# A change to a kernel

A Trainium2 kernel in raw Bass. Each change is traced through the code before it is run; then its result is given, and at the end why.

## The inputs

The reference program's inputs, by name, type and shape:

~~~text
x: float32 [625, 768]
src: int32 [20000]
dst: int32 [20000]
L0_gnn_W1s: float32 [768, 768]
L0_gnn_b1s: float32 [768]
L0_gnn_W1d: float32 [768, 768]
L0_gnn_b1d: float32 [768]
L0_gnn_attn1: float32 [8, 96]
L0_gnn_ln1_w: float32 [768]
L0_gnn_ln1_b: float32 [768]
L0_gnn_Wos: float32 [768, 768]
L0_gnn_bos: float32 [768]
L0_gnn_Wod: float32 [768, 768]
L0_gnn_bod: float32 [768]
L0_gnn_attno: float32 [1, 768]
L0_gnn_lno_w: float32 [768]
L0_gnn_lno_b: float32 [768]
L0_ffn_gate_w: float32 [768, 16]
L0_ffn_gate_b: float32 [16]
L0_ffn_fc1_w: float32 [16, 768, 1536]
L0_ffn_fc1_b: float32 [16, 1536]
L0_ffn_ln_w: float32 [16, 1536]
L0_ffn_ln_b: float32 [16, 1536]
L0_ffn_fc2_w: float32 [16, 1536, 768]
L0_ffn_fc2_b: float32 [16, 768]
~~~

## The kernel

This version passes the check below. Parts that the changes do not touch are left out, as marked.

~~~python
import concourse.bass as bass
from concourse import mybir
from contextlib import ExitStack, contextmanager
F32 = mybir.dt.float32
F16 = mybir.dt.float16
I32 = mybir.dt.int32
ALU = mybir.AluOpType
ACT = mybir.ActivationFunctionType
AX = mybir.AxisListType
N, D, E_GNN = 625, 768, 20000
P, T = 125, 5
ET = E_GNN // P
KD = D // 128
HALF = D // 2
SLOPE, EPS = 0.2, 1e-5
ABSENT = -1e30
TRASH = N * N
G = 8
LAG_B, LAG_S = 2, 5
X, FF = 16, 1536
TOP = 3
KF = FF // 128
S = 128
SHARED = (N + S - 1) // S
MAXT = SHARED + (N * TOP + X * (S - 1)) // S
MINT = SHARED + (N * TOP + S - 1) // S
# ... lines 27 to 44 left out
def gnn_moe(nc, a, out):
    top = ExitStack()
    with top:
        def sb(name, shape, dt=F32, ctx=top):
            return ctx.enter_context(nc.sbuf_tensor(name, shape, dt))
        def dram(name, shape, dt=F32):
            return nc.dram_tensor(name, shape, dt, kind="Internal").ap()
        bank = [top.enter_context(nc.psum_tensor(f"bank{i}", [128, 512], F32)) for i in range(8)]
        x_rows = sb("x_rows", [P, T, D])
        ident = sb("ident", [128, 128])
        eps = sb("eps", [128, 1])
        before = sb("before", [P, P])
        ones = sb("ones", [P, P])
        slot_out = dram("slot_out", (NTAB * S, D))
        gnn = ExitStack()
        with gnn:
            graph_layers(nc, a, gnn, sb, dram, bank, x_rows, ident, eps, before, ones, slot_out)
        moe = ExitStack()
        with moe:
            mixture(nc, a, out, moe, sb, dram, bank, x_rows, ident, eps, before, ones, slot_out)
def row_stats(nc, chain, src, width, stats, mv):
    parts = width // (384 if width == D else 512)
    step = width // parts
    for c in range(parts):
        last = nc.vector.bn_stats(stats[:, c, :], src[:, c * step:(c + 1) * step])
        if c < parts - 1:
            last.then_inc(chain.sem, 1)
            chain.n += 1
    chain(last)
    chain(nc.vector.bn_aggr(mv, stats[:, 0:parts, :].rearrange("p c s -> p (c s)")))
def graph_layers(nc, a, gnn, sb, dram, bank, x_rows, ident, eps, before, ones, slot_out):
    def gb(name, shape, dt=F32):
        return sb(name, shape, dt, gnn)
    xn = gb("xn", [P, T, D])
    fs = gb("fs", [P, T, D])
    counts = gb("counts", [P, T, N])
    edge_idx = gb("edge_idx", [P, ET, 3], I32)
    end_f = gb("end_f", [P, 2, ET])
    src_iota = gb("src_iota", [P, N], F16)
    weights = gb("weights", [128, 2, KD, D])
    vecs = gb("vecs", [P, 5, D])
    attn_s = gb("attn_s", [P, 2, D])
    mv = gb("mv", [P, T, 2])
    stats = gb("stats", [P, 2, 6])
    std = gb("std", [P, T])
    rstd = gb("rstd", [P, T])
# ... lines 91 to 95 left out
    logit_tab = [dram(f"logit_tab{k}", (N * N + P, heads[k])) for k in range(2)]
    fs_tab = [dram(f"fs_tab{k}", (N, D + heads[k])) for k in range(2)]
    fd_tab = [dram(f"fd_tab{k}", (N, D + heads[k])) for k in range(2)]
    with stage(nc) as (prep, sem):
        absent = sb("absent", [128, N * 8], F32, prep)
# ... lines 101 to 112 left out
        with nc.Block() as block:
            @block.sync
            def _(sp):
                sp.dma_start(x_rows[:], a["x"].rearrange("(t p) d -> p t d", p=P)).then_inc(x_in, 16)
                sp.wait_ge(absent_ok, 1)
                tab0 = logit_tab[0][0:N * N, :].rearrange("(t p s) h -> t p (s h)", t=T, p=P)
                for t in range(T):
                    sp.dma_start(tab0[t], absent[0:P, :]).then_inc(tab_set, 16)
                sp.dma_start(logit_tab[1][0:N * N, :].rearrange("(p s) h -> p (s h)", p=P),
                             absent[0:P, 0:N * T]).then_inc(tab_set, 16)
                row = MINT * S
                blocks = 0
                while row < NTAB * S:
                    per = min(6, (NTAB * S - row) // 128)
                    sp.dma_start(slot_out[row:row + 128 * per, :].rearrange("(p r) d -> p (r d)", p=128),
                                 absent[:, 0:per * D]).then_inc(tab_set, 16)
# ... lines 129 to 132 left out
            def _(pool):
                nc.gpsimd.memset(absent[:], ABSENT).then_inc(absent_ok, 1)
                link = Chain(pool, pool_chain)
                link(nc.gpsimd.memset(ident[:], 0.0))
                link(nc.gpsimd.affine_select(out=ident[:], in_=ident[:], compare_op=ALU.not_equal, fill=1.0,
# ... lines 138 to 146 left out
                nc.gpsimd.iota(src_iota[:], pattern=[[1, N]], base=0, channel_multiplier=0,
                               allow_small_or_imprecise_dtypes=True).then_inc(const_ok, 1)
            @block.scalar
            def _(act):
# ... lines 151 to 154 left out
                nc.scalar.activation(std[:], mv[:, :, 1], ACT.Sqrt, bias=eps[0:P, :]).then_inc(prep_act, 1)
            @block.vector
            def _(dve):
# ... lines 158 to 161 left out
                link(nc.vector.scalar_tensor_tensor(out=key[:], in0=end_f[:, 1, :], scalar=float(N),
                                                    in1=end_f[:, 0, :], op0=ALU.mult, op1=ALU.add))
                dve.wait_ge(x_in, 16)
                for t in range(T):
                    row_stats(nc, link, x_rows[:, t, :], D, stats, mv[:, t, :])
# ... lines 167 to 169 left out
                link(nc.vector.reciprocal(rstd[:], std[:]))
                for t in range(T):
                    link(nc.vector.tensor_scalar(xn[:, t, :], x_rows[:, t, :], mv[:, t, 0:1], rstd[:, t:t + 1],
                                                 ALU.subtract, ALU.mult))
                with dve.Fori(0, ET // 8) as g:
# ... lines 175 to 177 left out
                    for b in range(2):
                        dve.wait_ge(keys_turned, 2 * g + b + 1)
                        for u in range(4):
                            last = nc.vector.scalar_tensor_tensor(
                                out=junk[:, u, :], in0=bank[b][0:P, u * P:(u + 1) * P],
                                scalar=key_col[:, b, u:u + 1], in1=later[:], op0=ALU.is_equal, op1=ALU.mult,
                                accum_out=repeats[:, bass.ds(g * 8 + 4 * b + u, 1)])
                            last.then_inc(keys_read, 1)
                            dve.wait_ge(keys_read, g * 8 + 4 * b + u + 1)
                link(nc.vector.tensor_scalar(repeats[:], repeats[:], 1.0, None, ALU.min))
                link(nc.vector.tensor_scalar(tmp[:], key[:], -1.0, trash[:, 0:1], ALU.mult, ALU.add))
                link(nc.vector.tensor_tensor(tmp[:], tmp[:], repeats[:], ALU.mult))
                link(nc.vector.tensor_tensor(tmp[:], tmp[:], key[:], ALU.add))
                link(nc.vector.tensor_copy(edge_idx[:, :, 2], tmp[:]))
            @block.tensor
            def _(pe):
                pe.wait_ge(const_ok, 1)
                with pe.Fori(0, ET // 8) as g:
                    for b in range(2):
                        pe.wait_ge(cols_ok, 2 * g + b + 1)
                        pe.wait_ge(keys_read, g * 8)
                        for u in range(4):
                            last = nc.tensor.transpose(bank[b][0:P, u * P:(u + 1) * P],
                                                       key_col[:, b, u:u + 1].to_broadcast([P, P]),
                                                       ident[0:P, 0:P])
                        last.then_inc(keys_turned, 1)
    for k in range(2):
        H = heads[k]
        HD = D // H
        Ws, Wd, bs, bd, attn, ln_w, ln_b = inputs(k)
        with stage(nc) as (project, sem):
            xT = sb(f"xT{k}", [128, KD, N], F32, project)
            table_rows = sb(f"table_rows{k}", [P, 4, D + H], F32, project)
            prod = sb(f"prod{k}", [P, D], F32, project)
            w_in = [sem(f"w_in{k}{c}") for c in range(2)]
            vec_in, turned, xT_ok = sem(f"vec_in{k}"), sem(f"turned{k}"), sem(f"xT_ok{k}")
            proj_ok, proj_read = sem(f"proj_ok{k}"), sem(f"proj_read{k}")
            tab_row_ok, tab_out, pchain = sem(f"tab_row_ok{k}"), [sem(f"tab_out{k}{u}") for u in range(4)], sem(f"pchain{k}")
            with nc.Block() as block:
                @block.sync
                def _(sp):
                    for c, w in enumerate((Ws, Wd)):
                        sp.dma_start(weights[:, c], w.rearrange("(k p) n -> p k n", p=128)).then_inc(w_in[c], 16)
                    for n in range(2 * T):
                        t, c = divmod(n, 2)
# ... lines 223 to 228 left out
                def _(act):
                    for c, v in enumerate((bs, bd, attn, ln_w, ln_b)):
                        flat = v if len(v.shape) == 1 else v.rearrange("h d -> (h d)")
                        act.dma_start(vecs[:, c, :], flat.partition_broadcast(P)).then_inc(vec_in, 16)
                    for n in range(2 * T):
                        act.wait_ge(turned, n + 1)
                        t, h = divmod(n, 2)
                        nc.scalar.copy(xT[:, 3 * h:3 * h + 3, t * P:(t + 1) * P],
                                       bank[4 + n % 4][:, 0:3 * P].rearrange("p (k n) -> p k n", k=3)).then_inc(xT_ok, 1)
                @block.tensor
                def _(pe):
                    for n in range(2 * T):
                        t, h = divmod(n, 2)
                        if n >= 4:
                            pe.wait_ge(xT_ok, n - 3)
                        for u in range(3):
                            c = 3 * h + u
                            last = nc.tensor.transpose(bank[4 + n % 4][:, u * P:(u + 1) * P],
                                                       xn[:, t, c * 128:(c + 1) * 128], ident[0:P, 0:P])
                        last.then_inc(turned, 1)
                    for n in range(2 * T):
                        t, c = divmod(n, 2)
# ... lines 251 to 254 left out
                        for h in range(2):
                            for kk in range(KD):
                                last = nc.tensor.matmul(bank[2 * (n % 2) + h][0:P, 0:HALF],
                                                        xT[:, kk, t * P:(t + 1) * P],
                                                        weights[:, c, kk, h * HALF:(h + 1) * HALF],
                                                        start=(kk == 0), stop=(kk == KD - 1))
                        last.then_inc(proj_ok, 1)
                @block.vector
                def _(dve):
                    link = Chain(dve, pchain)
                    dve.wait_ge(vec_in, 16 * 5)
                    link(nc.vector.tensor_scalar(attn_s[:, 0, :], vecs[:, 2, :], SLOPE, None, ALU.mult))
                    link(nc.vector.tensor_scalar(attn_s[:, 1, :], vecs[:, 2, :], 1.0 - SLOPE, None, ALU.mult))
                    for n in range(2 * T):
                        t, c = divmod(n, 2)
# ... lines 270 to 272 left out
                        for h in range(2):
                            last = nc.vector.tensor_tensor(table_rows[:, n % 4, h * HALF:(h + 1) * HALF],
                                                           bank[2 * (n % 2) + h][0:P, 0:HALF],
                                                           vecs[:, c, h * HALF:(h + 1) * HALF], ALU.add)
                            if h == 0:
                                link(last)
                        last.then_inc(proj_read, 1)
                        dve.wait_ge(proj_read, n + 1)
                        row = table_rows[:, n % 4, 0:D]
                        if c == 0:
                            link(nc.vector.tensor_copy(fs[:, t, :], row))
                        link(nc.vector.tensor_tensor(prod[:], row, attn_s[:, 0, :], ALU.mult))
                        nc.vector.tensor_reduce(table_rows[:, n % 4, D:D + H],
                                                prod[:].rearrange("p (h d) -> p h d", h=H),
                                                AX.X, ALU.add).then_inc(tab_row_ok, 1)
                        dve.wait_ge(tab_row_ok, n + 1)
        with stage(nc) as (edges, sem):
            z = sb(f"z{k}", [P, G, D + H], F32, edges)
            logit = sb(f"logit{k}", [P, G, H], F32, edges)
            idx = sb(f"idx{k}", [P, G, 3], I32, edges)
            relu = sb(f"relu{k}", [P, 2, D], F32, edges)
            part = sb(f"part{k}", [P, 2, H], F32, edges)
# ... lines 295 to 298 left out
            if k == 0:
                hot = sb("hot", [P, 2, 2, N], F16, edges)
                hot_ok, counted = sem("hot_ok"), sem("counted")
                REST = N - 512
            with nc.Block() as block:
                @block.gpsimd
                def _(pool):
# ... lines 306 to 317 left out
                    def add_destination(u, g):
                        pool.wait_ge(src_in[u], g * 16 + 16)
                        nc.gpsimd.sem_inc(go, 1)
                        nc.gpsimd.indirect_dma_start(
                            z[:, u, :], None, fd_tab[k],
                            bass.IndirectOffsetOnAxis(ap=idx[:, u, 1:2], axis=0),
                            compute_op=ALU.add).then_inc(sum_in[u], 16)
                    def scatter(u, n):
                        pool.wait_ge(logit_ok, n + 1)
                        pool.wait_ge(scattered, n * 16)
                        nc.gpsimd.sem_inc(go, 1)
                        nc.gpsimd.indirect_dma_start(
                            logit_tab[k], bass.IndirectOffsetOnAxis(ap=idx[:, u, 2:3], axis=0),
                            logit[:, u, :], None).then_inc(scattered, 16)
                    for u in range(G):
                        gather_source(u, u, 0, False)
                        if u >= LAG_B:
                            add_destination(u - LAG_B, 0)
                        if u >= LAG_S:
                            scatter(u - LAG_S, u - LAG_S)
                    with pool.Fori(1, ET // G) as g:
                        for u in range(G):
                            gather_source(u, g * G + u, g, True)
                            if u >= LAG_B:
                                add_destination(u - LAG_B, g)
                            else:
                                add_destination(u - LAG_B + G, g - 1)
                            scatter((u - LAG_S) % G, g * G + u - LAG_S)
                    for u in range(LAG_B):
                        add_destination(G - LAG_B + u, ET // G - 1)
                    for u in range(LAG_S):
                        scatter(G - LAG_S + u, ET - LAG_S + u)
                    pool.wait_ge(scattered, 16 * ET)
                @block.vector
                def _(dve):
                    def reduce_tile(u, n, g, again):
                        b = u % 2
                        if k == 0:
                            if again or u >= 2:
                                dve.wait_ge(counted, n - 1)
                            for c in range(2):
                                nc.vector.tensor_scalar(hot[:, b, c, :], src_iota[:], end_f[:, c, bass.ds(n, 1)],
                                                        None, ALU.is_equal).then_inc(hot_ok, 1)
                        dve.wait_ge(sum_in[u], g * 16 + 16)
                        if again:
                            dve.wait_ge(scattered, (n + 1 - G) * 16)
                        if H == 1:
                            nc.vector.scalar_tensor_tensor(out=relu[:, b, :], in0=z[:, u, 0:D], scalar=0.0,
                                                           in1=attn_s[:, 1, :], op0=ALU.max, op1=ALU.mult,
                                                           accum_out=part[:, b, :]).then_inc(part_ok, 1)
                        else:
                            nc.vector.scalar_tensor_tensor(out=relu[:, b, :], in0=z[:, u, 0:D], scalar=0.0,
                                                           in1=attn_s[:, 1, :], op0=ALU.max,
                                                           op1=ALU.mult).then_inc(relu_ok, 1)
                            dve.wait_ge(relu_ok, n + 1)
                            nc.vector.tensor_reduce(part[:, b, :], relu[:, b, :].rearrange("p (h d) -> p h d", h=H),
                                                    AX.X, ALU.add).then_inc(part_ok, 1)
                        dve.wait_ge(part_ok, n + 1)
                        nc.vector.tensor_tensor(logit[:, u, :], part[:, b, :], z[:, u, D:D + H],
                                                ALU.add).then_inc(logit_ok, 1)
                    for u in range(G):
                        reduce_tile(u, u, 0, False)
                    with dve.Fori(1, ET // G) as g:
                        for u in range(G):
                            reduce_tile(u, g * G + u, g, True)
                    if k == 0:
                        dve.wait_ge(counted, ET)
                        for t in range(T):
                            nc.vector.tensor_copy(counts[:, t, 0:512], bank[t][0:P, :])
                            nc.vector.tensor_copy(counts[:, t, 512:N],
                                                  bank[5 + t // 4][0:P, (t % 4) * REST:(t % 4 + 1) * REST])
                if k == 0:
                    @block.tensor
                    def _(pe):
                        def count_tile(u, n, first, final):
                            pe.wait_ge(hot_ok, 2 * n + 2)
                            for t in range(T):
                                dst_hot = hot[:, u % 2, 1, t * P:(t + 1) * P]
                                nc.tensor.matmul(bank[t][0:P, :], dst_hot, hot[:, u % 2, 0, 0:512],
                                                 start=first, stop=final, skip_group_check=True)
                                last = nc.tensor.matmul(
                                    bank[5 + t // 4][0:P, (t % 4) * REST:(t % 4 + 1) * REST], dst_hot,
                                    hot[:, u % 2, 0, 512:N], start=first and t % 4 == 0, stop=final,
                                    skip_group_check=True)
                            last.then_inc(counted, 1)
                        for u in range(G):
                            count_tile(u, u, u == 0, False)
                        with pe.Fori(1, ET // G) as g:
# ... lines 406 to 425 stand in the diff
                    tab = logit_tab[k][0:N * N, :].rearrange("(t p s) h -> t p (s h)", t=T, p=P)
                    for t in range(T):
                        if t >= 2:
                            sp.wait_ge(exp_ok, (t - 1) * H)
# ... lines 430 to 528 stand in the diff
    gate_w, gate_b, fc1_w, fc1_b, ln_w, ln_b, fc2_w, fc2_b = (
        a["L0_ffn_" + n] for n in ("gate_w", "gate_b", "fc1_w", "fc1_b", "ln_w", "ln_b", "fc2_w", "fc2_b"))
    token_rows = dram("token_rows", (N, D))
    slot_token = dram("slot_token", (NTAB * S, 1), I32)
    topv = mb("topv", [P, TOP, T])
    slot_i = mb("slot_i", [P, TOP * T], I32)
    tile_expert = mb("tile_expert", [1, NTAB], I32)
    last_tile = mb("last_tile", [1, 1], I32)
    with stage(nc) as (route, sem):
        def rb(name, shape, dt=F32):
            return sb(name, shape, dt, route)
        xf = rb("xf", [P, T, D])
        xfT = rb("xfT", [128, KD, N])
        gw = rb("gw", [128, KD, X])
        gbias = rb("gbias", [P, X])
        mv, stats = rb("r_mv", [P, T, 2]), rb("r_stats", [P, 2, 6])
        std, rstd = rb("r_std", [P, T]), rb("r_rstd", [P, T])
        pr = rb("pr", [P, T, X])
        m = rb("m", [P, T])
        eq = rb("eq", [P, T, X])
        chosen = rb("chosen", [P, TOP, T, X])
        sel = rb("sel", [P, T, X])
        pos = rb("pos", [P, T, X])
        total = rb("total", [P, X])
        tiles = rb("tiles", [P, X])
        more = rb("more", [P, X])
        ends = rb("tile_ends", [P, X])
        one_x = rb("one_x", [P, X])
        iota_x = rb("iota_x", [P, X])
        iota_j = rb("iota_j", [1, NTAB])
        at_or_past = rb("at_or_past", [1, NTAB, X])
        expert_f = rb("expert_f", [1, NTAB])
        slot_f = rb("slot_f", [P, TOP, T])
        token_id = rb("token_id", [P, T], I32)
        first_f = rb("first_f", [NTAB, S])
        row_is_shared = rb("row_is_shared", [NTAB, S])
        first_i = rb("first_i", [NTAB, S], I32)
        g_in, r_chain, r_var, r_std, xf_ok, x_out = (sem(s) for s in ("g_in", "r_chain", "r_var", "r_std_ok", "xf_ok", "x_out"))
        r_turned, xfT_ok, score_ok, sel_ok, pos_ok, exp_in, exp_out, r_const, r_pool = (
            sem(s) for s in ("r_turned", "xfT_ok", "score_ok", "sel_ok", "pos_ok", "exp_in", "exp_out", "r_const", "r_pool"))
        first_ok, first_out, slots_ok, slot_out_ok = (sem(s) for s in ("first_ok", "first_out", "slots_ok", "slot_out_ok"))
        with nc.Block() as block:
            @block.sync
            def _(sp):
                sp.dma_start(gw[:], gate_w.rearrange("(k p) e -> p k e", p=128)).then_inc(g_in, 16)
                sp.dma_start(gbias[:], gate_b.partition_broadcast(P)).then_inc(g_in, 16)
                sp.wait_ge(first_ok, 1)
                sp.dma_start(slot_token.rearrange("(j s) o -> j (s o)", s=S), first_i[:]).then_inc(first_out, 16)
                sp.wait_ge(xf_ok, T)
                sp.dma_start(token_rows.rearrange("(t p) d -> p t d", p=P), xf[:]).then_inc(x_out, 16)
                sp.wait_ge(x_out, 16)
            @block.gpsimd
            def _(pool):
                link = Chain(pool, r_pool)
                link(nc.gpsimd.iota(iota_x[:], pattern=[[1, X]], base=0, channel_multiplier=0,
                                    allow_small_or_imprecise_dtypes=True))
                link(nc.gpsimd.iota(iota_j[:], pattern=[[1, NTAB]], base=0, channel_multiplier=0,
                                    allow_small_or_imprecise_dtypes=True))
                link(nc.gpsimd.iota(token_id[:], pattern=[[P, T]], base=0, channel_multiplier=1))
                link(nc.gpsimd.iota(first_f[:], pattern=[[1, S]], base=0, channel_multiplier=S,
                                    allow_small_or_imprecise_dtypes=True))
                link(nc.gpsimd.memset(one_x[:], 1.0))
                nc.gpsimd.memset(row_is_shared[:], 1.0).then_inc(r_const, 1)
                pool.wait_ge(first_out, 16)
                pool.wait_ge(slots_ok, 1)
                for n in range(TOP * T):
                    if n:
                        pool.wait_ge(slot_out_ok, 16 * n)
                    nc.gpsimd.indirect_dma_start(
                        slot_token, bass.IndirectOffsetOnAxis(ap=slot_i[:, n:n + 1], axis=0),
                        token_id[:, n % T:n % T + 1], None).then_inc(slot_out_ok, 16)
                pool.wait_ge(slot_out_ok, 16 * TOP * T)
            @block.scalar
            def _(act):
                act.wait_ge(r_var, 1)
                nc.scalar.activation(std[:], mv[:, :, 1], ACT.Sqrt, bias=eps[0:P, :]).then_inc(r_std, 1)
                for n in range(2 * T):
                    t, h = divmod(n, 2)
                    act.wait_ge(r_turned, n + 1)
                    nc.scalar.copy(xfT[:, 3 * h:3 * h + 3, t * P:(t + 1) * P],
                                   bank[n % 4][:, 0:3 * P].rearrange("p (k n) -> p k n", k=3)).then_inc(xfT_ok, 1)
                act.wait_ge(exp_in, 1)
                nc.scalar.activation(pr[:], pr[:], ACT.Exp).then_inc(exp_out, 1)
            @block.tensor
            def _(pe):
                for n in range(2 * T):
                    t, h = divmod(n, 2)
# ... lines 616 to 618 left out
                    for u in range(3):
                        c = 3 * h + u
                        last = nc.tensor.transpose(bank[n % 4][:, u * P:(u + 1) * P],
                                                   xf[:, t, c * 128:(c + 1) * 128], ident[0:P, 0:P])
                    last.then_inc(r_turned, 1)
                pe.wait_ge(g_in, 32)
                for t in range(T):
                    pe.wait_ge(xfT_ok, 2 * t + 2)
                    for c in range(KD):
                        last = nc.tensor.matmul(bank[4][0:P, t * X:(t + 1) * X], xfT[:, c, t * P:(t + 1) * P],
                                                gw[:, c, :], start=(c == 0), stop=(c == KD - 1))
                last.then_inc(score_ok, 1)
                pe.wait_ge(sel_ok, 1)
                for t in range(T):
                    for c in range(t + 1):
                        last = nc.tensor.matmul(bank[5][0:P, t * X:(t + 1) * X], before[:] if c == t else ones[:],
                                                sel[:, c, :], start=(c == 0), stop=(c == t))
                for c in range(T):
                    last = nc.tensor.matmul(bank[6][0:P, 0:X], ones[:], sel[:, c, :], start=(c == 0), stop=(c == T - 1))
                last.then_inc(pos_ok, 1)
            @block.vector
            def _(dve):
                link = Chain(dve, r_chain)
                for t in range(T):
                    row_stats(nc, link, x_rows[:, t, :], D, stats, mv[:, t, :])
                nc.vector.tensor_copy(stats[:, 0, :], stats[:, 1, :]).then_inc(r_var, 1)
                dve.wait_ge(r_var, 1)
                dve.wait_ge(r_std, 1)
                link(nc.vector.reciprocal(rstd[:], std[:]))
                for t in range(T):
                    nc.vector.tensor_scalar(xf[:, t, :], x_rows[:, t, :], mv[:, t, 0:1], rstd[:, t:t + 1],
                                            ALU.subtract, ALU.mult).then_inc(xf_ok, 1)
                dve.wait_ge(r_const, 1)
                link(nc.vector.tensor_scalar(row_is_shared[:], first_f[:], float(SHARED * S), None, ALU.is_lt))
                link(nc.vector.tensor_scalar(first_f[:], first_f[:], float(N - 1), None, ALU.min))
                link(nc.vector.tensor_tensor(first_f[:], first_f[:], row_is_shared[:], ALU.mult))
# ... lines 655 to 657 left out
                link(nc.vector.tensor_tensor(pr[:], bank[4][0:P, 0:T * X].rearrange("p (t e) -> p t e", t=T),
                                             gbias[:].unsqueeze(1).to_broadcast([P, T, X]), ALU.add))
# ... lines 660 to 664 left out
                link(nc.vector.tensor_reduce(m[:], pr[:], AX.X, ALU.add))
                link(nc.vector.reciprocal(m[:], m[:]))
                link(nc.vector.tensor_tensor(pr[:], pr[:], m[:].unsqueeze(2).to_broadcast([P, T, X]), ALU.mult))
                for c in range(TOP):
# ... lines 669 to 671 left out
                    link(nc.vector.tensor_scalar(eq[:], eq[:], float(X), None, ALU.mult))
                    link(nc.vector.tensor_tensor(eq[:], eq[:], iota_x[:].unsqueeze(1).to_broadcast([P, T, X]), ALU.add))
# ... lines 674 to 676 left out
                    link(nc.vector.scalar_tensor_tensor(out=pr[:], in0=chosen[:, c], scalar=-4.0, in1=pr[:],
                                                        op0=ALU.mult, op1=ALU.add))
                link(nc.vector.tensor_tensor(sel[:], chosen[:, 0], chosen[:, 1], ALU.add))
                nc.vector.tensor_tensor(sel[:], sel[:], chosen[:, 2], ALU.add).then_inc(sel_ok, 1)
                dve.wait_ge(pos_ok, 1)
                link(nc.vector.tensor_copy(total[:], bank[6][0:P, 0:X]))
                link(nc.vector.tensor_scalar(tiles[:], total[:], 0.0, None, ALU.is_gt))
                for c in range(1, SHARED):
                    link(nc.vector.tensor_scalar(more[:], total[:], float(c * S), None, ALU.is_gt))
                    link(nc.vector.tensor_tensor(tiles[:], tiles[:], more[:], ALU.add))
                link(nc.vector.tensor_tensor_scan(ends[:], one_x[:], tiles[:], float(SHARED), ALU.mult, ALU.add))
                link(nc.vector.tensor_tensor(more[:], ends[:], tiles[:], ALU.subtract))
                link(nc.vector.tensor_scalar(more[:], more[:], float(S), None, ALU.mult))
                link(nc.vector.tensor_tensor(pos[:], bank[5][0:P, 0:T * X].rearrange("p (t e) -> p t e", t=T),
                                             more[:].unsqueeze(1).to_broadcast([P, T, X]), ALU.add))
                for c in range(TOP):
                    link(nc.vector.tensor_tensor(eq[:], chosen[:, c], pos[:], ALU.mult))
                    link(nc.vector.tensor_reduce(slot_f[:, c, :], eq[:], AX.X, ALU.add))
# ... lines 695 to 697 left out
                link(nc.vector.tensor_reduce(expert_f[:], at_or_past[:], AX.X, ALU.add))
                link(nc.vector.tensor_scalar(expert_f[:], expert_f[:], float(X - 1), None, ALU.min))
                link(nc.vector.tensor_copy(tile_expert[:], expert_f[:]))
                link(nc.vector.tensor_scalar(last_tile[:], ends[0:1, X - 1:X], -1.0, None, ALU.add))
    with stage(nc) as (ff, sem):
# ... lines 703 to 705 left out
        w2 = fb("w2", [128, KF, D])
        xg = fb("xg", [S, D])
# ... lines 708 to 712 left out
        y = fb("y", [S, D])
        row1 = fb("row1", [1, 3 * FF])
        row2 = fb("row2", [1, D])
        all1 = fb("all1", [S, 3 * FF])
        all2 = fb("all2", [S, D])
        mv, stats = fb("e_mv", [S, 2]), fb("e_stats", [S, 3, 6])
        std, rstd = fb("e_std", [S, 1]), fb("e_rstd", [S, 1])
# ... lines 720 to 728 left out
        with nc.Block() as block:
# ... lines 730 to 808 left out
            def _(pe):
                def turn_tokens(j, again):
                    pe.wait_ge(xg_in, 16 * (j + 1))
                    for c in range(KD):
                        last = nc.tensor.transpose(bank[5 + c // 4][:, (c % 4) * S:(c % 4 + 1) * S],
                                                   xg[:, c * 128:(c + 1) * 128], ident[:])
                    last.then_inc(x_turned, 1)
                def first_product(j, slices, again):
                    for c in slices:
# ... lines 818 to 822 left out
                        for b in range(3):
                            last = nc.tensor.matmul(bank[b][:], xgT[:, c, :], w1[:, c, b * 512:(b + 1) * 512],
                                                    start=(c == 0), stop=(c == KD - 1))
                        last.then_inc(w1_used, 1)
                def turn_hidden(j):
                    pe.wait_ge(hn_ok, j + 1)
                    pe.wait_ge(xgT_ok, 2 * (j + 2))
                    for b in range(3):
                        for u in range(4):
                            c = 4 * b + u
                            last = nc.tensor.transpose(bank[5 + b][:, u * S:(u + 1) * S],
                                                       hn[:, c * 128:(c + 1) * 128], ident[:])
                        last.then_inc(h_turned, 1)
                def second_product(j, slices, again):
                    for c in slices:
# ... lines 838 to 843 left out
                        for b in range(2):
                            last = nc.tensor.matmul(bank[3 + b][:, 0:HALF], hT[:, c, :],
                                                    w2[:, c, b * HALF:(b + 1) * HALF],
                                                    start=(c == 0), stop=(c == KF - 1))
                        if c % 2:
                            last.then_inc(w2_used, 1)
# ... lines 850 to 867 left out
            def _(act):
                def copy_tokens(j):
                    act.wait_ge(x_turned, j + 1)
                    act.wait_ge(w1_used, j * KD)
                    nc.scalar.copy(xgT[:, 0:4, :].rearrange("p k s -> p (k s)"), bank[5][:]).then_inc(xgT_ok, 1)
                    nc.scalar.copy(xgT[:, 4:6, :].rearrange("p k s -> p (k s)"), bank[6][:, 0:2 * S]).then_inc(xgT_ok, 1)
                def hidden(j):
# ... lines 875 to 879 left out
                    nc.scalar.activation(std[:], mv[:, 1:2], ACT.Sqrt, bias=eps[:]).then_inc(std_ok, 1)
                def copy_hidden(j, again):
                    for b in range(3):
# ... lines 883 to 885 left out
                        nc.scalar.copy(hT[:, 4 * b:4 * b + 4, :].rearrange("p k s -> p (k s)"),
                                       bank[5 + b][:]).then_inc(hT_ok, 1)
# ... lines 888 to 907 left out
            def _(dve):
                def hidden(j, again):
# ... lines 910 to 913 left out
                    for b in range(3):
                        nc.vector.tensor_tensor(h[:, b * 512:(b + 1) * 512], bank[b][:],
                                                all1[:, b * 512:(b + 1) * 512], ALU.add).then_inc(biased, 1)
                    for b in range(3):
                        dve.wait_ge(gelu_ok, 3 * j + b + 1)
                        nc.vector.bn_stats(stats[:, b, :], h[:, b * 512:(b + 1) * 512]).then_inc(stat_ok, 1)
# ... lines 920 to 923 left out
                    nc.vector.bn_aggr(mv[:], stats[:].rearrange("p c s -> p (c s)")).then_inc(aggr_ok, 1)
                    dve.wait_ge(aggr_ok, j + 1)
                    nc.vector.scalar_tensor_tensor(out=h[:], in0=h[:], scalar=mv[:, 0:1], in1=all1[:, FF:2 * FF],
                                                   op0=ALU.subtract, op1=ALU.mult).then_inc(centred, 1)
                    dve.wait_ge(std_ok, j + 1)
                    nc.vector.reciprocal(rstd[:], std[:]).then_inc(rstd_ok, 1)
# ... lines 930 to 933 left out
                    nc.vector.scalar_tensor_tensor(out=hn[:], in0=h[:], scalar=rstd[:, 0:1], in1=all1[:, 2 * FF:3 * FF],
                                                   op0=ALU.mult, op1=ALU.add).then_inc(hn_ok, 1)
                def output(j, again):
# ... lines 937 to 940 left out
                    for b in range(2):
                        nc.vector.tensor_tensor(y[:, b * HALF:(b + 1) * HALF], bank[3 + b][:, 0:HALF],
                                                all2[:, b * HALF:(b + 1) * HALF], ALU.add).then_inc(y_sb, 1)
# ... lines 944 to 951 left out
    with stage(nc) as (last_stage, sem):
        gathered = sb("gathered", [P, TOP * T, D], F32, last_stage)
        shared = sb("shared", [P, T, D], F32, last_stage)
        slots_in = [sem(f"slots_in{t}") for t in range(T)]
        shared_in, f_chain, row_done, written = sem("shared_in"), sem("f_chain"), sem("row_done"), sem("written")
        with nc.Block() as block:
            @block.sync
            def _(sp):
                sp.dma_start(shared[:], slot_out[0:N, :].rearrange("(t p) d -> p t d", p=P)).then_inc(shared_in, 16)
                for t in range(T):
                    sp.wait_ge(row_done, t + 1)
                    sp.dma_start(out[t * P:(t + 1) * P, :], x_rows[:, t, :]).then_inc(written, 16)
# ... lines 964 to 973 left out
            def _(dve):
                link = Chain(dve, f_chain)
                dve.wait_ge(shared_in, 16)
                for t in range(T):
                    link(nc.vector.tensor_tensor(x_rows[:, t, :], x_rows[:, t, :], shared[:, t, :], ALU.add))
                    dve.wait_ge(slots_in[t], 16 * TOP)
                    for c in range(TOP):
                        last = nc.vector.scalar_tensor_tensor(out=x_rows[:, t, :], in0=gathered[:, c * T + t, :],
                                                              scalar=topv[:, c, t:t + 1], in1=x_rows[:, t, :],
                                                              op0=ALU.mult, op1=ALU.add)
                        if c < TOP - 1:
                            link(last)
                    last.then_inc(row_done, 1)
def kernel(**inputs):
# ... lines 988 to 997 left out
    out = nc.dram_tensor("out_0", (N, D), F32, kind="ExternalOutput").ap()
# ... lines 999 to 1001 left out
~~~

## The check

Each version is built for the chip and then run in the instruction-level simulator with its race detector on. The run must end, and the outputs must be finite and agree with the reference within bounds. A version can fail by a data race, a semaphore race, a deadlock, NaN or inf, wrong values, a read of memory that it has not written, or a refusal by the build. The simulator fills memory that was never written with NaN and refuses most reads of bytes that still belong to an earlier tile. The race detector takes semaphore waits and drains, with what follows from them, as order. Queue order serves between TensorE's matmuls and transposes, except in the row-tile case below; on another engine it does not order a compute instruction's write after an earlier compute instruction's read, whatever the distance. It also counts as data races, when nothing orders them, two engines on one PSUM bank and 32-partition quadrant, reads included; two matmuls from different row tiles of one tiling mode into one bank and quadrant; and two Pool instructions in which different Q7 cores both read or both write the same 16 partitions, the cores being counted from each operand's start partition. A wait on an engine's compute instruction covers its earlier compute instructions. Most reads of SBUF or PSUM bytes last written under another tensor's name are refused, padding included.

## Change 1, to the kernel above

~~~diff
--- before.py
+++ after.py
@@ -406,20 +406,21 @@
                             for u in range(G):
                                 count_tile(u, g * G + u, False, False)
         with stage(nc) as (attend, sem):
+            LEAD, RING = min(2, H), 4
+            HEADS = T * H
             pair = sb(f"pair{k}", [P, 2, N, H], F32, attend)
-            prob = sb(f"prob{k}", [P, H, N], F32, attend)
+            prob = sb(f"prob{k}", [P, RING, N], F32, attend)
             probT = sb(f"probT{k}", [P, 2, T, P], F32, attend)
-            negmax = sb(f"negmax{k}", [P, H], F32, attend)
-            den = sb(f"den{k}", [P, H], F32, attend)
+            negmax = sb(f"negmax{k}", [P, 2, H], F32, attend)
+            den = sb(f"den{k}", [P, 2, H], F32, attend)
             rden = sb(f"rden{k}", [P, H], F32, attend)
             o = sb(f"o{k}", [P, D], F32, attend)
             o_neg = sb(f"o_neg{k}", [P, D], F32, attend)
-            res = sb(f"res{k}", [P, T, D], F32, attend) if k == 1 else None
+            res = sb(f"res{k}", [P, T, D], F32, attend) if k == 1 else xn
             pair_in = [sem(f"pair_in{k}{u}") for u in range(2)]
             max_ok, exp_ok, prob_ok, turned, probT_ok, summed, achain, neg_ok, elu_ok, std_ok, mul_ok, var_ok = (
                 sem(f"{s}{k}") for s in ("max_ok", "exp_ok", "prob_ok", "p_turned", "probT_ok", "summed", "achain",
                                          "neg_ok", "elu_ok", "std_ok", "mul_ok", "a_var_ok"))
-            cols = [(h * HD, HD) for h in range(H)] if H > 1 else [(0, HALF), (HALF, HALF)]
             with nc.Block() as block:
                 @block.sync
                 def _(sp):
@@ -430,99 +431,121 @@
                         sp.dma_start(pair[:, t % 2].rearrange("p s h -> p (s h)"), tab[t]).then_inc(pair_in[t % 2], 16)
                 @block.tensor
                 def _(pe):
-                    for t in range(T):
-                        for h in range(H):
-                            n = t * H + h
-                            b = 2 + 2 * (n % 2)
-                            pe.wait_ge(prob_ok, n + 1)
-                            if n >= 2:
-                                pe.wait_ge(probT_ok, 2 * (n - 1))
+                    def turn(n):
+                        b = 4 + 2 * (n % 2)
+                        pe.wait_ge(prob_ok, n + 1)
+                        if n >= 2:
+                            pe.wait_ge(probT_ok, 2 * (n - 1))
+                        for c in range(T):
+                            to = bank[b][0:P, c * P:(c + 1) * P] if c < 4 else bank[b + 1][0:P, 0:P]
+                            last = nc.tensor.transpose(to, prob[:, n % RING, c * P:(c + 1) * P], ident[0:P, 0:P])
+                        last.then_inc(turned, 1)
+                    def weighted_sum(n):
+                        t, h = divmod(n, H)
+                        pe.wait_ge(probT_ok, 2 * (n + 1))
+                        if t >= 2 and h == 0:
+                            pe.wait_ge(mul_ok, 2 * (t - 1))
+                        for lo, w in ([(h * HD, HD)] if H > 1 else [(0, HALF), (HALF, HALF)]):
                             for c in range(T):
-                                to = bank[b][0:P, c * P:(c + 1) * P] if c < 4 else bank[b + 1][0:P, 0:P]
-                                last = nc.tensor.transpose(to, prob[:, h, c * P:(c + 1) * P], ident[0:P, 0:P])
-                            last.then_inc(turned, 1)
-                            pe.wait_ge(probT_ok, 2 * (n + 1))
-                            if t >= 1 and h == 0:
-                                pe.wait_ge(mul_ok, 2 * t)
-                            for lo, w in ([cols[h]] if H > 1 else cols):
-                                for c in range(T):
-                                    last = nc.tensor.matmul(bank[lo // HALF][0:P, lo % HALF:lo % HALF + w],
-                                                            probT[:, n % 2, c, :], fs[:, c, lo:lo + w],
-                                                            start=(c == 0), stop=(c == T - 1))
-                            last.then_inc(summed, 1)
+                                last = nc.tensor.matmul(
+                                    bank[2 * (t % 2) + lo // HALF][0:P, lo % HALF:lo % HALF + w],
+                                    probT[:, n % 2, c, :], fs[:, c, lo:lo + w], start=(c == 0), stop=(c == T - 1))
+                        last.then_inc(summed, 1)
+                    turn(0)
+                    for n in range(HEADS):
+                        if n + 1 < HEADS:
+                            turn(n + 1)
+                        weighted_sum(n)
                 @block.scalar
                 def _(act):
-                    for t in range(T):
-                        for h in range(H):
-                            n = t * H + h
-                            if h == 0:
-                                act.wait_ge(max_ok, t + 1)
-                            if t >= 1:
-                                act.wait_ge(turned, n - H + 1)
-                            nc.scalar.activation(prob[:, h, :], pair[:, t % 2, :, h], ACT.Exp,
-                                                 bias=negmax[:, h:h + 1]).then_inc(exp_ok, 1)
-                        for h in range(H):
-                            n = t * H + h
-                            act.wait_ge(turned, n + 1)
-                            if n >= 2:
-                                act.wait_ge(summed, n - 1)
-                            b = 2 + 2 * (n % 2)
-                            nc.scalar.copy(probT[:, n % 2, 0:4, :].rearrange("p c q -> p (c q)"),
-                                           bank[b][0:P, 0:4 * P]).then_inc(probT_ok, 1)
-                            nc.scalar.copy(probT[:, n % 2, 4, :], bank[b + 1][0:P, 0:P]).then_inc(probT_ok, 1)
+                    def exps(n):
+                        t, h = divmod(n, H)
+                        act.wait_ge(max_ok, t + 1)
+                        if n >= RING:
+                            act.wait_ge(turned, n - RING + 1)
+                        nc.scalar.activation(prob[:, n % RING, :], pair[:, t % 2, :, h], ACT.Exp,
+                                             bias=negmax[:, t % 2, h:h + 1]).then_inc(exp_ok, 1)
+                    def copy_turned(n):
+                        act.wait_ge(turned, n + 1)
+                        if n >= 2:
+                            act.wait_ge(summed, n - 1)
+                        b = 4 + 2 * (n % 2)
+                        nc.scalar.copy(probT[:, n % 2, 0:4, :].rearrange("p c q -> p (c q)"),
+                                       bank[b][0:P, 0:4 * P]).then_inc(probT_ok, 1)
+                        nc.scalar.copy(probT[:, n % 2, 4, :], bank[b + 1][0:P, 0:P]).then_inc(probT_ok, 1)
+                    def elu(t):
                         act.wait_ge(neg_ok, t + 1)
                         nc.scalar.activation(o_neg[:], o_neg[:], ACT.Exp).then_inc(elu_ok, 1)
+                    for n in range(LEAD):
+                        exps(n)
+                    for n in range(HEADS):
+                        if n + LEAD < HEADS:
+                            exps(n + LEAD)
+                        copy_turned(n)
+                        if n >= H and n % H == min(1, H - 1):
+                            elu(n // H - 1)
+                    elu(T - 1)
                     act.wait_ge(var_ok, 1)
                     nc.scalar.activation(std[:], mv[:, :, 1], ACT.Sqrt, bias=eps[0:P, :]).then_inc(std_ok, 1)
                 @block.vector
                 def _(dve):
                     link = Chain(dve, achain)
-                    for t in range(T):
+                    def maxima(t):
                         dve.wait_ge(pair_in[t % 2], 16 * (t // 2 + 1))
-                        if t >= 1:
-                            dve.wait_ge(exp_ok, t * H)
-                        nc.vector.tensor_reduce(negmax[:], pair[:, t % 2].rearrange("p s h -> p h s"),
+                        if t >= 2:
+                            dve.wait_ge(exp_ok, (t - 1) * H)
+                        nc.vector.tensor_reduce(negmax[:, t % 2, :], pair[:, t % 2].rearrange("p s h -> p h s"),
                                                 AX.X, ALU.max, negate=True).then_inc(max_ok, 1)
-                        for h in range(H):
-                            n = t * H + h
-                            dve.wait_ge(exp_ok, n + 1)
-                            nc.vector.tensor_tensor_reduce(prob[:, h, :], prob[:, h, :], counts[:, t, :], 1.0, 0.0,
-                                                           ALU.mult, ALU.add, den[:, h:h + 1]).then_inc(prob_ok, 1)
+                    def weigh(n):
+                        t, h = divmod(n, H)
+                        dve.wait_ge(exp_ok, n + 1)
+                        nc.vector.tensor_tensor_reduce(prob[:, n % RING, :], prob[:, n % RING, :], counts[:, t, :],
+                                                       1.0, 0.0, ALU.mult, ALU.add,
+                                                       den[:, t % 2, h:h + 1]).then_inc(prob_ok, 1)
+                    def finish(t):
                         dve.wait_ge(prob_ok, (t + 1) * H)
-                        link(nc.vector.tensor_scalar(den[:], den[:], 1e-30, None, ALU.max))
-                        link(nc.vector.reciprocal(rden[:], den[:]))
+                        link(nc.vector.tensor_scalar(rden[:], den[:, t % 2, :], 1e-30, None, ALU.max))
+                        link(nc.vector.reciprocal(rden[:], rden[:]))
                         dve.wait_ge(summed, (t + 1) * H)
                         for c in range(2):
                             hh = max(H // 2, 1)
                             scale = rden[:, (c * hh) % H:(c * hh) % H + hh]
                             nc.vector.tensor_tensor(
                                 o[:, c * HALF:(c + 1) * HALF].rearrange("p (h d) -> p h d", h=hh),
-                                bank[c][0:P, 0:HALF].rearrange("p (h d) -> p h d", h=hh),
+                                bank[2 * (t % 2) + c][0:P, 0:HALF].rearrange("p (h d) -> p h d", h=hh),
                                 scale.unsqueeze(2).to_broadcast([P, hh, HALF // hh]), ALU.mult).then_inc(mul_ok, 1)
                         dve.wait_ge(mul_ok, 2 * t + 2)
                         nc.vector.tensor_scalar(o_neg[:], o[:], 0.0, None, ALU.min).then_inc(neg_ok, 1)
                         dve.wait_ge(elu_ok, t + 1)
                         link(nc.vector.scalar_tensor_tensor(out=o[:], in0=o[:], scalar=0.0, in1=o_neg[:],
                                                             op0=ALU.max, op1=ALU.add))
-                        dest = xn[:, t, :] if k == 0 else res[:, t, :]
                         if k == 0:
-                            link(nc.vector.scalar_tensor_tensor(out=dest, in0=o[:], scalar=-1.0, in1=dest,
-                                                                op0=ALU.add, op1=ALU.add))
+                            link(nc.vector.scalar_tensor_tensor(out=res[:, t, :], in0=o[:], scalar=-1.0,
+                                                                in1=res[:, t, :], op0=ALU.add, op1=ALU.add))
                         else:
-                            link(nc.vector.tensor_scalar(dest, o[:], -1.0, None, ALU.add))
-                        row_stats(nc, link, dest, D, stats, mv[:, t, :])
+                            link(nc.vector.tensor_scalar(res[:, t, :], o[:], -1.0, None, ALU.add))
+                        row_stats(nc, link, res[:, t, :], D, stats, mv[:, t, :])
+                    maxima(0)
+                    for n in range(HEADS):
+                        t, h = divmod(n, H)
+                        if h == H // 2 and t + 1 < T:
+                            maxima(t + 1)
+                        weigh(n)
+                        if n >= H and h == min(1, H - 1):
+                            finish(t - 1)
+                    finish(T - 1)
                     nc.vector.tensor_copy(stats[:, 0, :], stats[:, 1, :]).then_inc(var_ok, 1)
                     dve.wait_ge(var_ok, 1)
                     dve.wait_ge(std_ok, 1)
                     link(nc.vector.reciprocal(rstd[:], std[:]))
                     for t in range(T):
-                        dest = xn[:, t, :] if k == 0 else res[:, t, :]
-                        link(nc.vector.scalar_tensor_tensor(out=dest, in0=dest, scalar=mv[:, t, 0:1],
+                        link(nc.vector.scalar_tensor_tensor(out=res[:, t, :], in0=res[:, t, :], scalar=mv[:, t, 0:1],
                                                             in1=vecs[:, 3, :], op0=ALU.subtract, op1=ALU.mult))
-                        link(nc.vector.scalar_tensor_tensor(out=dest, in0=dest, scalar=rstd[:, t:t + 1],
-                                                            in1=vecs[:, 4, :], op0=ALU.mult, op1=ALU.add))
+                        link(nc.vector.scalar_tensor_tensor(out=res[:, t, :], in0=res[:, t, :],
+                                                            scalar=rstd[:, t:t + 1], in1=vecs[:, 4, :],
+                                                            op0=ALU.mult, op1=ALU.add))
                         if k == 1:
-                            link(nc.vector.tensor_tensor(x_rows[:, t, :], x_rows[:, t, :], dest, ALU.add))
+                            link(nc.vector.tensor_tensor(x_rows[:, t, :], x_rows[:, t, :], res[:, t, :], ALU.add))
 def mixture(nc, a, out, moe, sb, dram, bank, x_rows, ident, eps, before, ones, slot_out):
     def mb(name, shape, dt=F32):
         return sb(name, shape, dt, moe)
~~~

### Trace

1. Diff, in order.
 - Allocations: `LEAD`, `RING = 4`, `HEADS`; `prob` becomes [P, RING, N]; `negmax` and `den` gain two slots; `res` aliases `xn` for k = 0; `cols` goes.
 - PE: `turn` uses banks 4-7, `weighted_sum` banks 0-3 by tile parity; `turn(n+1)` is issued ahead of `weighted_sum(n)`; the `mul_ok` wait moves to t >= 2.
 - ACT: `exps` leads by `LEAD`; slot waits use `turned`; `elu` is delayed into the next tile.
 - DVE: `maxima(t+1)` is issued midway through tile t; `finish(t-1)` comes after the first heads of tile t; `rden` is computed in place.
 - Tail: `dest` becomes `res[:, t, :]`.

2. Shapes. `tab0` writes rows of `s h` from `absent[0:P, :]`, width N*8, with s = 625, so H = 8 for k = 0; k = 1 is written with N*T per partition over P partitions, so H = 1. Space per partition: at k = 0 `prob` falls from 20000 to 10000 B, while `negmax` and `den` grow by 32 B each. At k = 1 `prob` grows from 2500 to 10000 B, but `pair` there is 5000 B against 40000 B at k = 0, so that stage is still the smaller one even with `res` at 15360 B.

3. Ring of `prob`. Can `exps(n)` overwrite a slot in use? `act.wait_ge(turned, n - RING + 1)`: for n = 4 the wait is turned >= 1, so `turn(0)` has finished reading slot 0. `turn(0)` itself waited for `prob_ok` 1, which covers the DVE in-place write. n = 39 waits for 36, `turn(35)`, slot 3. At k = 1 only n = 4 wraps. The read in `weigh(n)` follows `exp_ok` n+1, and `turn(n)` follows `prob_ok` n+1. Every slot handoff has a wait.

4. `pair` and `negmax`. SP reloads slot t%2 after `exp_ok` (t-1)*H, which is all exps through tile t-2; those waited for `max_ok`, so `maxima(t-2)` has finished reading too. `maxima(t)` for t >= 2 waits for the same count before rewriting `negmax[:, t % 2, :]`; t = 2, H = 8: 8 exps, tile 0 done. `maxima(1)` has no exp wait, but writes slot 1 for the first time. Its `pair_in[1]` wait is 16*(1//2+1) = 16; t = 2 waits for 32 on `pair_in[0]`. The second DMA on that semaphore is issued only after the first was consumed, so increments cannot mix.

5. `den` and `rden`. `weigh` of tile t writes `den[:, t % 2, h]`; the last reader of that slot is the `tensor_scalar` in `finish(t-2)`, followed by a `link` wait. For H = 8 `finish(0)` runs at n = 9, before `weigh(16)`; for H = 1 it runs at n = 1, before `weigh(2)`. `finish(t-1)` waits for `prob_ok` t*H before reading, which covers all heads of its tile. `rden` is rewritten only after the preceding `mul_ok` wait has covered both multiplies. Queue order alone is not relied upon here.

6. PSUM of the sums. Does PE write a bank that DVE reads? Tile t uses banks 2*(t%2) and +1. `finish(t-1)` reads the other pair while PE fills tile t's. PE returns to the pair at tile t+1 after `mul_ok` 2*t: for t' = t+1 the wait is 2*(t'-1), exactly the two increments of each finish through t'-2. H = 8: head 4 has lo = 384, bank 1, column 0; head 3 spans 288-384 in bank 0. For H = 1 the halves go to the two banks. Each accumulation group closes before the next begins in its bank, so a cleared bit harms no open sum; the Trainium skill (PSUM) warns only of two groups open at once.

7. PSUM of the transposes. `b = 4 + 2*(n % 2)`, so pairs 4,5 and 6,7, disjoint from 0-3. `turn(n)` waits for `probT_ok` 2*(n-1), both copies of n-2 from that pair. ACT reads after `turned` n+1, and PE's next transposes go to the other pair. Columns reach 500 of 512. `probT[:, n % 2]` is rewritten after `summed` n-1, `weighted_sum(n-2)`. PE reads it after `probT_ok` 2*(n+1). No bank has two engines at once.

8. Does the new order deadlock at H = 8? Start: DVE issues `maxima(0)`, ACT exps 0, 1, 2, DVE weighs, PE turns 0, ACT copies 0, PE turns 1 and sums 0. Boundary: ACT at n = 6 needs `exps(8)`, so `max_ok` 2, given by `maxima(1)` at DVE n = 4, which waits only for its load. At DVE n = 9 `finish(0)` waits for `summed` 8. `weighted_sum(7)` follows `turn(8)`, which needs `prob_ok` 9, already issued by `weigh(8)`. Then `elu_ok` 1 is needed: ACT first runs `exps(11)` (turned 8), `copy_turned(9)` (turned 10, summed 8). `turn(9)` needs `prob_ok` 10, from `weigh(9)` before the finish, and `probT_ok` 16. All precede the block, so `elu(0)` gets `neg_ok` 1 and runs. Later, `weighted_sum(16)` needs `mul_ok` 2, from `finish(0)`.

9. The same at H = 1, `LEAD` 1, with `min(1, H - 1)` = 0. DVE: `maxima(0)`, `maxima(1)`, `weigh(0)`; `maxima(2)` waits for exp 1 and the load with `exp_ok` 1; `weigh(1)` takes `exps(1)`, which ACT issues before `copy_turned(0)`. `finish(0)` needs `summed` 1: `turn(1)` has `prob_ok` 2, then `weighted_sum(0)`. ACT at n = 1 runs `exps(2)` with `max_ok` 3, already issued, then `copy_turned(1)`, `elu(0)`. End: n = 4 skips exps, copies 4 (turned 5, summed 3), runs `elu(3)`, `elu(4)`. `weighted_sum(4)` needs `mul_ok` 6 from `finish(2)`. No cycle remains.

10. `o` and `o_neg`. `o` is next written by `finish(t+1)` after the linked residual op; `o_neg` after the linked read following `elu_ok`. `elu` waits for `neg_ok`, with one increment per tile in order. At k = 0 `res = xn`, the same buffer as the old `dest`, filled by normalisation; at k = 1 `res[:, t, :]` is written before `row_stats`. `row_stats` ends with a chain call on `bn_aggr` before `stats` is reused. The bodies of `stage` and `Chain` are not printed.

11. New operands: the DVE read of `den[:, t % 2, :]` is [P, H], matching `rden`; the ACT bias is [P, 1]; all partitions start at 0. Each semaphore is incremented by one engine, and the counts per tile (such as 1, H, 2, 2H) agree with the waits.

12. Weighing: no fault was found. The riskiest access is PE's write into a sum bank pair at tile t >= 2 while DVE finishes earlier tiles; `pe.wait_ge(mul_ok, 2 * (t - 1))` closes it. The forecast is a pass, with a little doubt left for the unprinted helpers.

Verdict before the run: it passes the check (chance of passing: 90 in 100).

### Result

The version passed the check.

## Why change 1 passed

A near version deadlocked:

~~~text
DeadlockException: Deadlock detected!
simulate(): machine quiescent with 14 timeline(s) still parked — deadlock:
  Core 0: DVE waits for ACT, ACT waits for DVE.
  The program has branches, so an instruction said to be still to come may never run.
  Core 0: DVE is stuck at I-3821 (TensorScalarPtr, kernel.py:520): elu_ok1 (Sem110) is 0 and must be >= 1. ACT I-3771 (Activation, kernel.py:478) would add 1, but comes 3 instructions after I-3766, where ACT is stuck; 4 more instructions would add to
~~~

From that version to this one:

~~~diff
--- before.py
+++ after.py
@@ -407,5 +407,5 @@
                                 count_tile(u, g * G + u, False, False)
         with stage(nc) as (attend, sem):
-            LEAD, RING = 2, 4
+            LEAD, RING = min(2, H), 4
             HEADS = T * H
             pair = sb(f"pair{k}", [P, 2, N, H], F32, attend)
~~~

The order of waits at k = 1 is where it could most easily have broken. There H = 1, so each tile is one head, and `exps(m)` needs `max_ok` m+1. On DVE, `maxima(t + 1)` is issued in the trip of tile t, ahead of `finish(t - 1)`, and that finish waits for `elu_ok` t.

`LEAD, RING = min(2, H), 4` gives LEAD = 1. In ACT's trip n = 1, `exps(2)` needs `max_ok` 3, which DVE supplies by `maxima(2)` before `finish(0)`. ACT then reaches `copy_turned(1)` and `elu(0)`. Later trips shift by one, and the last skips its exp.

With LEAD = 2, the same trip begins with `exps(3)`, which needs `max_ok` 4. `maxima(3)` is in DVE's trip 2, after `finish(0)`, which waits for `elu(0)`, queued behind `exps(3)` on ACT. The message fits: DVE is stuck on `elu_ok1`, 0 where 1 is needed, and ACT's I-3771 comes 3 instructions after I-3766, where ACT is stuck. The printed part does not name I-3766's semaphore; `max_ok1` is likely.

At k = 0 both versions have LEAD = 2. The rule, from the code and the message: an engine runs its queue in order, so a wait whose supplier sits behind it in such a cycle never ends.

On a chip. No chip run of this version is shown, and a pass in the simulator leaves that open.

The trace in hindsight. The forecast was right. Step 9 decided it: it took LEAD as 1 at H = 1 and placed `exps(2)` after `maxima(2)` and before `elu(0)`; in that trip the near version has `exps(3)` instead, whose `maxima(3)` comes only after `finish(0)`. Step 8 did the same for H = 8, where LEAD stays 2. Step 9 ran no middle trip at H = 1; n = 2 and n = 3 repeat the pattern, with `exps(3)` needing `maxima(3)` ahead of `finish(1)`, and `exps(4)` needing `maxima(4)` ahead of `finish(2)`. Step 10 rests partly on the left-out bodies of `stage` and `Chain`. The pass settles that doubt for the simulator only.

To carry over. When a change makes one engine run ahead by a fixed number of heads, trace the queues at the smallest head count: check that the wait of the lead item is met by work the other engine issues before it blocks on the first engine's later output.
